# A change to a kernel

A Trainium2 kernel in Tile for eight cores. Each change is traced through the code before it is run; then its result is given, and at the end why.

## The inputs

From the reference program:

~~~python
kernel_name = 'mk_conv_attn_hybrid_d2_conv_nchw256_r2_5fb6e2'
~~~

The reference program's inputs, by name, type and shape, before any split over the cores:

~~~text
x: bfloat16 [8, 128, 32, 32]
L0_conv_bn_gamma: bfloat16 [128]
L0_conv_bn_beta: bfloat16 [128]
L0_conv_bn_mean: bfloat16 [128]
L0_conv_bn_var: bfloat16 [128]
L0_conv_dw_w: bfloat16 [128]
L0_conv_pw_w: bfloat16 [384, 128]
L0_conv_out_w: bfloat16 [128, 128]
L0_conv_out_b: bfloat16 [128]
L1_attn_w_qkv: bfloat16 [384, 128]
L1_attn_w_proj: bfloat16 [128, 128]
L1_attn_qn_w: bfloat16 [2]
L1_attn_kn_w: bfloat16 [2]
L1_ffn_Wr: bfloat16 [128, 8]
L1_ffn_br: bfloat16 [8]
L1_ffn_W1: bfloat16 [8, 128, 128]
L1_ffn_b1: bfloat16 [8, 128]
L1_ffn_g1: bfloat16 [8, 128]
L1_ffn_be1: bfloat16 [8, 128]
L1_ffn_m1: bfloat16 [8, 128]
L1_ffn_v1: bfloat16 [8, 128]
L1_ffn_W2: bfloat16 [8, 128, 128]
L1_ffn_b2: bfloat16 [8, 128]
L1_ffn_g2: bfloat16 [8, 128]
L1_ffn_be2: bfloat16 [8, 128]
L1_ffn_m2: bfloat16 [8, 128]
L1_ffn_v2: bfloat16 [8, 128]
L1_ffn_Wo: bfloat16 [8, 128, 128]
L1_ffn_bo: bfloat16 [8, 128]
~~~

## The kernel

This version passes the check below.

~~~python
import ml_dtypes
import numpy as np
from concourse import mybir
F32 = mybir.dt.float32
BF = mybir.dt.bfloat16
ALU = mybir.AluOpType
ACTF = mybir.ActivationFunctionType
AX = mybir.AxisListType
NB = 8
GROUPS = [list(range(8))]
RING = (3, 3)
def input_shard_spec():
    return {"x": (("core_a", "core_b", "hbm"), None, None, None)}
def _consts():
    p = np.arange(128)
    ident = np.eye(128)
    qmask = ((p[:, None] % 32) // 2 == np.arange(16)[None, :]) * 1.0
    onehot = (p[:, None] // 32 == np.arange(4)[None, :]) * 1.0
    j = np.arange(64)
    m1 = (64 + j[None, :] >= p[:, None]) * 1.0
    m0 = (j[None, :] >= (p[:, None] % 64)) * 1.0
    a = np.concatenate([ident, qmask, onehot, m0, m1], axis=1)
    kt = np.arange(8)
    sel = ((p % 32)[:, None, None] == 4 * kt[None, :, None] + (p // 32)[None, None, :]) * 1.0
    pk = np.where((p >= 32) & (p < 40), p - 32, p)
    sel8 = np.broadcast_to((pk[:, None, None] == kt[None, :, None]), (128, 8, 128)) * 1.0
    return (
        a.astype(ml_dtypes.bfloat16),
        sel.reshape(128, 1024).astype(ml_dtypes.bfloat16),
        sel8.reshape(128, 1024).astype(ml_dtypes.bfloat16),
        sel8[:8].reshape(8, 1024).astype(np.float32),
    )
def kernel(tc, ins, outs):
    nc = tc.nc
    V, S, PE, G = nc.vector, nc.scalar, nc.tensor, nc.gpsimd
    ca, csel, csel8, csel8f = _consts()
    d_ca = nc.inline_tensor(ca, name="k_ca")
    d_sel = nc.inline_tensor(csel, name="k_sel")
    d_sel8 = nc.inline_tensor(csel8, name="k_sel8")
    d_sel8f = nc.inline_tensor(csel8f, name="k_sel8f")
    d_r = [nc.dram_tensor("r_bounce%d" % i, [4, 32, 128], BF) for i in range(NB)]
    d_w = [nc.dram_tensor("w_bounce%d" % i, [8, 128], BF) for i in range(NB)]
    x = ins["x"]
    out = outs[0].rearrange("b c h w -> c b (h w)")
    with (
        tc.sbuf_pool(name="const", bufs=1) as cp,
        tc.sbuf_pool(name="work", bufs=2) as wp,
        tc.sbuf_pool(name="e0", bufs=3) as e0p,
        tc.sbuf_pool(name="eoff", bufs=6) as ep,
        tc.psum_pool(name="sring", bufs=1) as sp,
        tc.psum_pool(name="opool", bufs=1) as op,
        tc.psum_pool(name="misc", bufs=1) as mp,
    ):
        turn = [0]
        def scap():
            return RING[turn[0] % len(RING)]
        def sbank():
            n, i = scap(), turn[0] % len(RING)
            turn[0] += 1
            return sp.tile([128, n, 512], F32, tag="S%d" % i, name="S"), n
        def misc(shape, dt=F32):
            return mp.tile(shape, dt, tag="m", name="m", padded_shape=None)
        x_sb = cp.tile([128, 1024], BF, name="x_sb")
        bnp = cp.tile([128, 5], BF, name="bnp")
        pw_ld = cp.tile([128, 3, 128], BF, name="pw_ld")
        c_a = cp.tile([128, ca.shape[1]], BF, name="c_a")
        bn = [ins["L0_conv_bn_" + k].rearrange("(p o) -> p o", o=1) for k in ("var", "gamma", "beta", "mean")]
        bn.append(ins["L0_conv_dw_w"].rearrange("(p o) -> p o", o=1))
        S.dma_start(out=x_sb[:], in_=x.rearrange("b c h w -> (b c) (h w)"))
        nc.sync.dma_start(out=bnp[:, 0:1], in_=bn[0])
        G.dma_start(out=bnp[:, 1:2], in_=bn[1])
        nc.sync.dma_start(out=pw_ld[:], in_=ins["L0_conv_pw_w"].rearrange("(a p) c -> p a c", p=128))
        S.dma_start(out=bnp[:, 4:5], in_=bn[4])
        G.dma_start(out=bnp[:, 2:3], in_=bn[2])
        nc.sync.dma_start(out=c_a[:], in_=d_ca[:, :])
        S.dma_start(out=bnp[:, 3:4], in_=bn[3])
        sel = cp.tile([128, 8, 128], BF, name="sel")
        G.dma_start(out=sel[:], in_=d_sel[:, :].rearrange("p (a b) -> p a b", a=8))
        wo_ld = cp.tile([128, 2, 128], BF, name="wo_ld")
        nc.sync.dma_start(out=wo_ld[:, 0, :], in_=ins["L0_conv_out_w"][:, :])
        nc.sync.dma_start(out=wo_ld[:, 1, :], in_=ins["L1_attn_w_proj"][:, :])
        pads = cp.tile([128, 128], BF, name="pads")
        V.memset(pads[:], 0.0)
        nc.sync.dma_start(out=pads[0:1, :], in_=ins["L0_conv_out_b"].rearrange("(o p) -> o p", o=1))
        wq_ld = cp.tile([128, 3, 128], BF, name="wq_ld")
        nc.sync.dma_start(out=wq_ld[:], in_=ins["L1_attn_w_qkv"].rearrange("(a p) c -> p a c", p=128))
        sel8 = cp.tile([128, 8, 128], BF, name="sel8")
        nc.sync.dma_start(out=sel8[:], in_=d_sel8[:, :].rearrange("p (a b) -> p a b", a=8))
        qkw = cp.tile([128, 2, 2], BF, name="qkw")
        for i, k in enumerate(("qn", "kn")):
            nc.sync.dma_start(out=qkw[:, i, :], in_=ins[f"L1_attn_{k}_w"][:].partition_broadcast(128))
        wr = cp.tile([128, 8], BF, name="wr")
        nc.sync.dma_start(out=wr[:], in_=ins["L1_ffn_Wr"][:, :])
        brb = cp.tile([128, 8], BF, name="brb")
        nc.sync.dma_start(out=brb[:], in_=ins["L1_ffn_br"][:].partition_broadcast(128))
        bop = cp.tile([128, 128], BF, name="bop")
        V.memset(bop[:], 0.0)
        nc.sync.dma_start(out=bop[0:8, :], in_=ins["L1_ffn_bo"][:, :])
        sel8f = cp.tile([8, 8, 128], F32, name="sel8f")
        nc.sync.dma_start(out=sel8f[:], in_=d_sel8f[:, :].rearrange("p (a b) -> p a b", a=8))
        p8 = cp.tile([8, 10, 128], BF, name="p8")
        for i, k in enumerate(("v1", "v2", "g1", "g2", "b1", "b2", "m1", "m2", "be1", "be2")):
            nc.sync.dma_start(out=p8[:, i, :], in_=ins["L1_ffn_" + k][:, :])
        wl = []
        for k in ("W1", "W2", "Wo"):
            w = cp.tile([128, 8, 128], BF, name="ld_" + k)
            nc.sync.dma_start(out=w[:], in_=ins["L1_ffn_" + k].rearrange("e d h -> d e h"))
            wl.append(w)
        W1l, W2l, Wo = wl
        ident = c_a[:, 0:128]
        qmask = c_a[:, 128:144]
        onehot = c_a[:, 144:148]
        m0 = c_a[:, 148:212]
        m1 = c_a[:, 212:276]
        Kt = cp.tile([128, 1024], BF, name="Kt")
        V6o = cp.tile([128, 8, 64, 6], BF, name="V6o")
        V6d = [cp.tile([128, 4, 16, 6], BF, name=f"V6d{i}") for i in range(3)]
        T = cp.tile([128, 8, 128], F32, name="T")
        wTp = [cp.tile([128, 128], BF, name=f"wTp{i}") for i in range(2)]
        G.memset(V6o[:], 1.0)
        for i in range(3):
            G.memset(V6d[i][:], 0.0)
            G.memset(V6d[i][0:64, :, 0:8, 2:3], 1.0)
            G.memset(V6d[i][64:128, :, 8:16, 2:3], 1.0)
            G.memset(V6d[i][:, :, :, 5:6], 1.0)
        for i in range(2):
            G.memset(wTp[i][:], 0.0)
        eps5 = cp.tile([128, 1], F32, name="eps5")
        V.memset(eps5[:], 1e-5)
        eps6 = cp.tile([128, 1], F32, name="eps6")
        V.memset(eps6[:], 1e-6)
        eps3 = cp.tile([128, 1], F32, name="eps3")
        V.memset(eps3[:], 1e-3)
        S.preload_act_table_set("natural_log_exp_and_others")
        def rsqrt(out_ap, in_ap, eps, shape, scale=1.0):
            n = in_ap.shape[0]
            tmp = wp.tile(shape, F32, tag="rs%d" % shape[1], name="rs")
            S.activation(tmp[0:n], in_ap, ACTF.Ln, bias=eps[0:n], scale=scale)
            S.activation(out_ap, tmp[0:n], ACTF.Exp, scale=-0.5)
        bnf = cp.tile([128, 8], F32, name="bnf")
        rsqrt(bnf[:, 0:1], bnp[:, 0:1], eps5, [128, 1])
        V.tensor_tensor(bnf[:, 1:2], bnp[:, 1:2], bnp[:, 4:5], ALU.mult)
        V.tensor_tensor(bnf[:, 2:3], bnf[:, 0:1], bnf[:, 1:2], ALU.mult)
        V.tensor_tensor(bnf[:, 3:4], bnp[:, 3:4], bnf[:, 2:3], ALU.mult)
        V.tensor_tensor(bnf[:, 4:5], bnp[:, 2:3], bnp[:, 4:5], ALU.mult)
        V.tensor_tensor(bnf[:, 5:6], bnf[:, 4:5], bnf[:, 3:4], ALU.subtract)
        xn = cp.tile([128, 1024], BF, name="xn")
        V.tensor_scalar(xn[:], x_sb[:], bnf[:, 2:3], bnf[:, 5:6], ALU.mult, ALU.add)
        pwT = cp.tile([128, 4, 3, 32], BF, name="pwT")
        tp = misc([128, 3, 128], BF)
        for a in range(3):
            PE.transpose(tp[:, a, :], pw_ld[:, a, :], ident)
        V.tensor_copy(pwT[:].rearrange("p n k c -> p (n k c)"), tp[:].rearrange("p a c -> p (a c)"))
        Q0 = cp.tile([128, 1024], BF, name="Q0")
        K0 = cp.tile([128, 1024], BF, name="K0")
        V0 = cp.tile([128, 8, 128], BF, name="V0")
        pw3 = cp.tile([128, 3, 128], BF, name="pw3")
        for kind in range(3):
            V.tensor_copy(pw3[:, kind, :].rearrange("p (n c) -> p n c", n=4), pwT[:, :, kind, :])
        for kind, dst in ((1, K0), (0, Q0)):
            ps, _ = sbank()
            for h in range(2):
                PE.matmul(ps[:, h, :], lhsT=pw3[:, kind, :], rhs=xn[:, 512 * h : 512 * h + 512], start=True, stop=True)
            (S.copy if kind == 1 else V.tensor_copy)(dst[:].rearrange("p (a b) -> p a b", a=2), ps[:, 0:2, :])
        ps, _ = sbank()
        for t in range(8):
            PE.matmul(ps[:, t // 4, 128 * (t % 4) : 128 * (t % 4) + 128], lhsT=xn[:, 128 * t : 128 * t + 128], rhs=pw3[:, 2, :], start=True, stop=True)
        S.copy(V0[:].rearrange("p (a b) c -> p a (b c)", a=2), ps[:, 0:2, :])
        wqkvT = cp.tile([128, 384], BF, name="wqkvT")
        woT = cp.tile([128, 2, 128], BF, name="woT")
        def late_weights():
            tp = misc([128, 2, 128], BF)
            for a in range(2):
                PE.transpose(tp[:, a, :], wo_ld[:, a, :], ident)
            S.copy(woT[:], tp[:])
            tp = misc([128, 3, 128], BF)
            for a in range(3):
                PE.transpose(tp[:, a, :], wq_ld[:, a, :], ident)
            S.copy(wqkvT[:], tp[:].rearrange("p a c -> p (a c)"))
        qmw = cp.tile([128, 16], F32, name="qmw")
        zero = cp.tile([128, 384], BF, name="zero")
        G.memset(zero[:], 0.0)
        def make_qmw():
            prod = cp.tile([128, 2], F32, name="qkprod")
            V.tensor_tensor(prod[:], qkw[:, 0, :], qkw[:, 1, :], ALU.mult)
            par = cp.tile([128, 2], F32, name="par")
            V.tensor_reduce(par[:], ident.rearrange("p (a d) -> p d a", d=2), AX.X, ALU.add)
            V.tensor_tensor(par[:], par[:], prod[:], ALU.mult)
            col = cp.tile([128, 1], F32, name="qcol")
            V.tensor_reduce(col[:], par[:], AX.X, ALU.add)
            V.tensor_scalar(qmw[:], qmask, col[:], float(1.0 / np.sqrt(2.0)), ALU.mult, ALU.mult)
            G.tensor_copy(qmx[:], qmw[:, :, None].to_broadcast([128, 16, 128]))
        qmx = cp.tile([128, 16, 128], BF, name="qmx")
        W1s = cp.tile([128, 8, 128], BF, name="W1s")
        W2s = cp.tile([128, 8, 128], BF, name="W2s")
        shc = cp.tile([128, 2, 8], F32, name="shc")
        def fold_ffn():
            sc = cp.tile([8, 2, 128], F32, name="ffsc")
            sh = cp.tile([8, 2, 128], BF, name="ffsh")
            tmp = cp.tile([8, 2, 128], F32, name="fftmp")
            rsqrt(sc[:].rearrange("p a b -> p (a b)"), p8[:, 0:2, :].rearrange("p a b -> p (a b)"), eps3, [8, 256])
            V.tensor_tensor(sc[:], sc[:], p8[:, 2:4, :], ALU.mult)
            V.tensor_tensor(tmp[:], p8[:, 4:6, :], p8[:, 6:8, :], ALU.subtract)
            V.tensor_tensor(tmp[:], tmp[:], sc[:], ALU.mult)
            V.tensor_tensor(tmp[:], tmp[:], p8[:, 8:10, :], ALU.add)
            yield
            for l, (Wl, Ws) in enumerate(((W1l, W1s), (W2l, W2s))):
                for hf in range(2):
                    yield
                    ps = misc([128, 4, 128])
                    for e in range(4):
                        PE.matmul(ps[:, e, :], lhsT=sel8f[:, 4 * hf + e, :], rhs=sc[:, l, :], start=True, stop=True)
                    V.tensor_tensor(Ws[:, 4 * hf : 4 * hf + 4, :], Wl[:, 4 * hf : 4 * hf + 4, :], ps[:], ALU.mult)
            ps = misc([128, 2, 8])
            for l in range(2):
                PE.matmul(ps[:, l, :], lhsT=tmp[:, l, :], rhs=sel8f[:, :, 0], start=True, stop=True)
            V.tensor_copy(shc[:], ps[:])
        INV = float(1.0 / np.sqrt(32.0))
        units0 = [(n, h) for h in range(2) for n in range(4)]
        E0s = {}
        def qk0(b, lo, cnt):
            q = slice(128 * b, 128 * b + 128)
            ps, _ = sbank()
            us = units0[lo : lo + cnt]
            for i in range(4):
                for u, (n, h) in enumerate(us):
                    r = slice(32 * n, 32 * n + 32)
                    kt = 4 * h + i
                    PE.matmul(ps[:, u, 128 * i : 128 * i + 128], lhsT=K0[r, 128 * kt : 128 * kt + 128], rhs=Q0[r, q], start=True, stop=True)
            return ps
        def exp0(b, lo, cnt, ps):
            if lo == 0:
                E0s[b] = e0p.tile([128, 8, 512], BF, tag="E0", name="E0")
            S.activation(E0s[b][:, lo : lo + cnt, :], ps[:, 0:cnt, :], ACTF.Exp, scale=INV)
        def L0(b, early):
            E0 = E0s[b]
            D = misc([128, 128])
            for u, (n, h) in enumerate(units0):
                for i in range(4):
                    kt = 4 * h + i
                    PE.matmul(D[:, 32 * n + 4 * kt : 32 * n + 4 * kt + 4], lhsT=E0[:, u, 128 * i : 128 * i + 128], rhs=onehot, start=True, stop=True)
            yield
            R = wp.tile([128, 128], BF, tag="R", name="R")
            with nc.allow_low_precision(reason="softmax weights are bf16"):
                V.reciprocal(R[:], D[:])
            yield
            tp = misc([128, 128], BF)
            PE.transpose(tp[:], R[:], ident)
            RT = wp.tile([128, 128], BF, tag="RT", name="RT")
            V.tensor_copy(RT[:], tp[:])
            yield
            if early:
                lo = 0
                while lo < 8:
                    ps, cnt = sbank()
                    cnt = min(cnt, 8 - lo)
                    us = units0[lo : lo + cnt]
                    for i in range(4):
                        for u, (n, h) in enumerate(us):
                            r = slice(32 * n, 32 * n + 32)
                            PE.matmul(ps[:, u, 128 * i : 128 * i + 128], lhsT=sel[r, 4 * h + i, :], rhs=RT[r, :], start=True, stop=True)
                    V.tensor_tensor(E0[:, lo : lo + cnt, :], E0[:, lo : lo + cnt, :], ps[:, 0:cnt, :], ALU.mult)
                    lo += cnt
                    yield
            else:
                nc.sync.dma_start(out=d_r[b].rearrange("y k q -> k y q"), in_=RT[:])
                RB = e0p.tile([128, 4, 8, 128], BF, tag="RB", name="RB", bufs=2)
                for yy in range(4):
                    nc.sync.dma_start(
                        out=RB[32 * yy : 32 * yy + 32].rearrange("p n k q -> p (n k q)"),
                        in_=d_r[b][yy].rearrange("k q -> (k q)").partition_broadcast(32),
                    )
                yield
                for h in range(2):
                    E4 = E0[:, 4 * h : 4 * h + 4, :].rearrange("p n (i q) -> p n i q", i=4)
                    V.tensor_tensor(E4, E4, RB[:, :, 4 * h : 4 * h + 4, :], ALU.mult)
                    yield
            O = misc([128, 4, 32])
            for n in range(4):
                for kt in range(8):
                    PE.matmul(
                        O[:, n, :], lhsT=E0[:, 4 * (kt // 4) + n, 128 * (kt % 4) : 128 * (kt % 4) + 128], rhs=V0[:, kt, 32 * n : 32 * n + 32],
                        start=(kt == 0), stop=(kt == 7),
                    )
            Os = wp.tile([128, 128], BF, tag="Os", name="Os")
            V.tensor_copy(Os[:], O[:].rearrange("p n c -> p (n c)"))
            yield
            tp = misc([128, 128], BF)
            PE.transpose(tp[:], Os[:], ident)
            OTs = wp.tile([128, 128], BF, tag="OTs", name="OTs")
            V.tensor_copy(OTs[:], tp[:])
            yield
            return OTs
        def layernorm(src, dst, tag):
            st = wp.tile([128, 6], F32, tag="st" + tag, name="st")
            mv = wp.tile([128, 2], F32, tag="mv" + tag, name="mv")
            V.bn_stats(st[:], src)
            V.bn_aggr(mv[:], st[:])
            rstd = wp.tile([128, 1], F32, tag="rstd" + tag, name="rstd")
            rsqrt(rstd[:], mv[:, 1:2], eps5, [128, 1])
            if dst is not None:
                V.tensor_copy(dst, src)
                src = dst
            y = wp.tile([128, 128], BF, tag=tag, name="lny")
            V.tensor_scalar(y[:], src, mv[:, 0:1], rstd[:], ALU.subtract, ALU.mult)
            yield
            tp = misc([128, 128], BF)
            PE.transpose(tp[:], y[:], ident)
            yT = wp.tile([128, 128], BF, tag=tag + "T", name="lnyT")
            V.tensor_copy(yT[:], tp[:])
            yield
            return yT
        Qms, sts = {}, {}
        def prep(b, OTs):
            q = slice(128 * b, 128 * b + 128)
            t = misc([128, 128])
            PE.matmul(t[:], lhsT=x_sb[:, q], rhs=ident, start=True, stop=False)
            PE.matmul(t[:], lhsT=sel8[:, 0, :], rhs=pads[:], start=False, stop=False)
            PE.matmul(t[:], lhsT=OTs[:], rhs=woT[:, 0, :], start=False, stop=True)
            yT = yield from layernorm(t[:], T[:, b, :], "ln1")
            qkv = misc([128, 512])
            PE.matmul(qkv[:, 0:384], lhsT=yT[:], rhs=wqkvT[:], start=True, stop=True)
            ydup = wp.tile([128, 2, 64], BF, tag="ydup", name="ydup")
            G.tensor_copy(ydup[:], yT[:, None, 0:64].to_broadcast([128, 2, 64]))
            PE.matmul(qkv[:, 384:512], lhsT=ydup[:].rearrange("p a b -> p (a b)"), rhs=wqkvT[:, 256:384], start=True, stop=True)
            yield
            qk3 = qkv[:, 0:256].rearrange("p (h d) -> p h d", d=2)
            sq = wp.tile([128, 128, 2], F32, tag="sq", name="sq")
            qks = wp.tile([128, 256], F32, tag="qks", name="qks")
            V.tensor_copy(qks[:], qkv[:, 0:256])
            qk3 = qks[:].rearrange("p (h d) -> p h d", d=2)
            vv = wp.tile([128, 2, 128], BF, tag="vv", name="vv")
            V.tensor_copy(vv[:], qkv[:, 256:512].rearrange("p (a b) -> p a b", a=2))
            V.tensor_tensor(sq[:], qk3, qk3, ALU.mult)
            ss = wp.tile([128, 128], F32, tag="ss", name="ss")
            V.tensor_tensor(ss[:], sq[:, :, 0], sq[:, :, 1], ALU.add)
            rr = wp.tile([128, 128], F32, tag="rr", name="rr")
            rsqrt(rr[:], ss[:], eps6, [128, 128], scale=0.5)
            yield
            v4 = vv[:, 0, :].rearrange("p (h d) -> p h d", d=2)
            vd = V6d[b % 3]
            v5 = vv[:, 0, :].rearrange("p (g s d) -> p g s d", g=4, d=2)
            v6 = vv[:, 1, :].rearrange("p (g s d) -> p g s d", g=4, d=2)
            G.tensor_copy(vd[0:64, :, 0:8, 0:2], v5[0:64, :, 0:8, :])
            G.tensor_copy(vd[64:128, :, 8:16, 0:2], v6[64:128, :, 8:16, :])
            G.tensor_copy(vd[:].rearrange("p g s c -> p (g s) c")[:, :, 3:5], v4)
            G.tensor_copy(V6o[:, b, :, 0:2], v4)
            G.tensor_copy(V6o[:, b, :, 3:5], v4)
            qkn = wp.tile([128, 256], BF, tag="qkn", name="qkn")
            V.tensor_tensor(
                qkn[:].rearrange("p (h d) -> p h d", d=2), qk3, rr[:, :, None].to_broadcast([128, 128, 2]), ALU.mult
            )
            yield
            tp = misc([128, 2, 128], BF)
            PE.transpose(tp[:, 0, :], qkn[:, 0:128], ident)
            PE.transpose(tp[:, 1, :], qkn[:, 128:256], ident)
            qT = wp.tile([128, 128], BF, tag="qT", name="qT")
            V.tensor_copy(qT[:], tp[:, 0, :])
            V.tensor_copy(Kt[:, q], tp[:, 1, :])
            Qm = wp.tile([128, 16, 128], BF, tag="Qm", name="Qm", bufs=3)
            V.tensor_tensor(Qm[:], qT[:, None, :].to_broadcast([128, 16, 128]), qmx[:], ALU.mult)
            Qms[b] = Qm
            yield
        def front(b, early=False):
            OTs = yield from L0(b, early)
            if b == 0:
                late_weights()
                make_qmw()
                yield
            yield from prep(b, OTs)
        ctx = {}
        def groups():
            for b in range(NB):
                a0, a1 = list(range(4)), list(range(8))
                off = [(kt, j, g) for kt in range(b) for j in range(4) for g in range(4)]
                seq = []
                cap = yield ("begin", b, None)
                while a0 or a1:
                    if cap == 2 and a0 or not a1:
                        us, a0 = a0[:2], a0[2:]
                        kind = "a0"
                    else:
                        us, a1 = a1[:cap], a1[cap:]
                        kind = "a1"
                    cap = yield (kind, b, us)
                while off:
                    us, off = off[:cap], off[cap:]
                    cap = yield ("off", b, us)
        def qk(kind, b, us):
            kd = 128 * b
            Qm = Qms[b]
            ps, _ = sbank()
            for i, u in enumerate(us):
                if kind == "a0":
                    r = slice(32 * u, 32 * u + 32)
                    for half in range(2):
                        PE.matmul(
                            ps[64 * half : 64 * half + 64, i, :], lhsT=Kt[r, kd : kd + 64],
                            rhs=Qm[r, 8 * half : 8 * half + 8, 0:64], start=True, stop=True,
                            tile_position=(32 * u, 64 * half), skip_group_check=True,
                        )
                elif kind == "a1":
                    g, jj = u % 4, u // 4
                    r = slice(32 * g, 32 * g + 32)
                    PE.matmul(ps[:, i, :], lhsT=Kt[r, kd : kd + 128], rhs=Qm[r, 8 * jj : 8 * jj + 8, 64:128], start=True, stop=True)
                else:
                    kt, j, g = u
                    r = slice(32 * g, 32 * g + 32)
                    PE.matmul(ps[:, i, :], lhsT=Kt[r, 128 * kt : 128 * kt + 128], rhs=Qm[r, 4 * j : 4 * j + 4, :], start=True, stop=True)
            return ps
        def begin(b):
            Ed = wp.tile([128, 2, 4, 8, 128], BF, tag="Ed", name="Ed")
            ctx[b] = [None, Ed, 0]
        def exps(kind, b, us, ps):
            Ed = ctx[b][1]
            n = len(us)
            if kind == "a0":
                Ea = wp.tile([128, 2, 512], BF, tag="Ea", name="Ea")
                S.activation(Ea[:, 0:n, :], ps[:, 0:n, :], ACTF.Exp)
                with tc.high_priority(offset=2000):
                    for jj in range(2):
                        V.tensor_tensor(
                            Ed[:, jj, us[0] : us[0] + n, :, 0:64].rearrange("p g s q -> p (g s) q"),
                            Ea[:, 0:n, :].rearrange("p g (s q) -> p (g s) q", q=64),
                            m0[:, None, :].to_broadcast([128, 8 * n, 64]), ALU.mult,
                        )
                return None
            if kind == "a1":
                eu = Ed[:].rearrange("p j g s q -> p (j g) s q")
                dst = eu[:, us[0] : us[0] + n, :, 64:128].rearrange("p u s q -> p (u s) q")
                S.activation(dst, ps[:, 0:n, :].rearrange("p u (s q) -> p (u s) q", q=64), ACTF.Exp)
                with tc.high_priority(offset=2000):
                    V.tensor_tensor(dst, dst, m1[:, None, :].to_broadcast([128, 8 * n, 64]), ALU.mult)
                return None
            E = ep.tile([128, 3, 512], BF, tag="E", name="E")
            S.activation(E[:, 0:n, :], ps[:, 0:n, :], ACTF.Exp)
            return E
        def zero_o(b):
            o = op.tile([128, 64, 6], F32, tag="o", name="o")
            PE.matmul(o[:].rearrange("p h c -> p (h c)"), lhsT=zero[:, 0:128], rhs=zero[:], start=True, stop=False, skip_group_check=True)
            ctx[b][0] = o
        def pvs(kind, b, us, E):
            o, Ed, _ = ctx[b]
            if kind != "off":
                ctx[b][2] += len(us)
                if ctx[b][2] == 12:
                    for s in range(16):
                        for g in range(4):
                            h = 16 * g + s
                            PE.matmul(o[:, h, :], lhsT=Ed[:, s // 8, g, s % 8, :], rhs=V6d[b % 3][:, g, s, :], start=False, stop=False, skip_group_check=True)
                return
            for i, (kt, j, g) in enumerate(us):
                for k in range(4):
                    h = 16 * g + 4 * j + k
                    PE.matmul(o[:, h, :], lhsT=E[:, i, 128 * k : 128 * k + 128], rhs=V6o[:, kt, h, :], start=False, stop=False, skip_group_check=True)
        def evac(b):
            o = ctx[b][0]
            osb = wp.tile([128, 64, 3], F32, tag="osb", name="osb", bufs=4)
            V.tensor_copy(osb[0:64], o[0:64, :, 0:3])
            V.tensor_copy(osb[64:128], o[64:128, :, 3:6])
            return osb
        def mid(b, osb):
            rc = wp.tile([128, 64], F32, tag="rc", name="rc")
            V.reciprocal(rc[:], osb[:, :, 2])
            y = wp.tile([128, 64, 2], BF, tag="y", name="y")
            V.tensor_tensor(y[:], osb[:, :, 0:2], rc[:, :, None].to_broadcast([128, 64, 2]), ALU.mult)
            yield
            tp = misc([128, 128], BF)
            PE.transpose(tp[:], y[:].rearrange("p h d -> p (h d)"), ident)
            yT = wp.tile([128, 128], BF, tag="yT", name="yT")
            V.tensor_copy(yT[:], tp[:])
            pr = misc([128, 128])
            PE.matmul(pr[:], lhsT=yT[:], rhs=woT[:, 1, :], start=True, stop=True)
            V.tensor_tensor(T[:, b, :], T[:, b, :], pr[:], ALU.add)
            yield
            t2b = wp.tile([128, 128], BF, tag="t2b", name="t2b", bufs=3)
            G.tensor_copy(t2b[:], T[:, b, :])
            lT = yield from layernorm(T[:, b, :], None, "ln2")
            lg = misc([128, 8])
            PE.matmul(lg[:], lhsT=lT[:], rhs=wr[:], start=True, stop=True)
            lgs = wp.tile([128, 8], F32, tag="lgs", name="lgs")
            V.tensor_copy(lgs[:], lg[:])
            lga = wp.tile([128, 8, 8], F32, tag="lga", name="lga")
            with tc.collective(replica_groups=GROUPS, shared_outs=[lga[:]], sems=1, stream="lg") as cc:
                inc = cc.remote_dma_broadcast_einops(lga[:], lgs[:], remote_sem=cc.sems[0], repeat="R p f -> S p R f")
                cc.wait_inc(cc.sems[0], inc, acquire=[lga[:]])
            yield
            h1 = wp.tile([128, 8, 128], BF, tag="h1", name="h1")
            h2 = wp.tile([128, 8, 128], BF, tag="h2", name="h2")
            for l, (Ws, src, dst) in enumerate(((W1s, None, h1), (W2s, h1, h2))):
                for hf in range(2):
                    ps = misc([128, 4, 128])
                    for e in range(4):
                        ee = 4 * hf + e
                        PE.matmul(ps[:, e, :], lhsT=Ws[:, ee, :], rhs=(lT[:] if src is None else src[:, ee, :]), start=True, stop=True)
                    for e in range(4):
                        ee = 4 * hf + e
                        V.tensor_scalar(dst[:, ee, :], ps[:, e, :], shc[:, l, ee : ee + 1], 0.0, ALU.add, ALU.max)
                    yield
            gs = wp.tile([128, 8], F32, tag="gs", name="gs")
            V.tensor_reduce(gs[:], lga[:].rearrange("p r e -> p e r"), AX.X, ALU.add)
            V.scalar_tensor_tensor(gs[:], gs[:], 0.125, brb[:], ALU.mult, ALU.add)
            gm = wp.tile([128, 4], F32, tag="gm", name="gm")
            V.tensor_reduce(gm[:, 0:1], gs[:], AX.X, ALU.max, negate=True)
            ge = wp.tile([128, 8], F32, tag="ge", name="ge")
            S.activation(ge[:], gs[:], ACTF.Exp, bias=gm[:, 0:1])
            yield
            V.tensor_reduce(gm[:, 1:2], ge[:], AX.X, ALU.add)
            V.reciprocal(gm[:, 2:3], gm[:, 1:2])
            gw = wp.tile([128, 8], BF, tag="gw", name="gw")
            V.tensor_scalar(gw[:], ge[:], gm[:, 2:3], None, ALU.mult)
            tp = misc([128, 128], BF)
            PE.transpose(tp[0:8, :], gw[:], ident)
            wT = wTp[b % 2]
            V.tensor_copy(wT[0:8, :], tp[0:8, :])
            yield
            if b < NB - 1:
                nc.sync.dma_start(out=d_w[b][:, :], in_=wT[0:8, :])
                wB = wp.tile([128, 8, 128], BF, tag="wB", name="wB")
                nc.sync.dma_start(out=wB[:].rearrange("p e t -> p (e t)"), in_=d_w[b].rearrange("e t -> (e t)").partition_broadcast(128))
                yield
                V.tensor_tensor(h2[:], h2[:], wB[:], ALU.mult)
                yield
            else:
                for hf in range(2):
                    ps = misc([128, 4, 128])
                    for e in range(4):
                        PE.matmul(ps[:, e, :], lhsT=sel8[:, 4 * hf + e, :], rhs=wT[:], start=True, stop=True)
                    V.tensor_tensor(h2[:, 4 * hf : 4 * hf + 4, :], h2[:, 4 * hf : 4 * hf + 4, :], ps[:], ALU.mult)
                    yield
            ps = misc([128, 128])
            PE.matmul(ps[:], lhsT=t2b[:], rhs=ident, start=True, stop=False)
            PE.matmul(ps[:], lhsT=bop[:], rhs=wT[:], start=False, stop=False)
            for e in range(8):
                PE.matmul(ps[:], lhsT=Wo[:, e, :], rhs=h2[:, e, :], start=False, stop=(e == 7))
            fin = wp.tile([128, 128], BF, tag="fin", name="fin")
            V.tensor_copy(fin[:], ps[:])
            fa = wp.tile([128, 8, 128], BF, tag="fa", name="fa")
            with tc.collective(replica_groups=GROUPS, shared_outs=[fa[:]], sems=1, stream="fin") as cc:
                inc = cc.remote_dma_broadcast_einops(fa[:], fin[:], remote_sem=cc.sems[0], repeat="R p f -> S p R f")
                cc.wait_inc(cc.sems[0], inc, acquire=[fa[:]])
            nc.sync.dma_start(out=out[:, :, 128 * b : 128 * b + 128], in_=fa[:])
            yield
        fq = {}
        mq = []
        cur = [0]
        def adv(it):
            it[1] = max(1, it[1] - 1)
            try:
                next(it[0])
                return True
            except StopIteration:
                return False
        def run_f(b):
            while b in fq:
                if not adv(fq[b]):
                    del fq[b]
        def run_m(name=None):
            while mq and (name is None or any(it[2] == name for it in mq)):
                if not adv(mq[0]):
                    mq.pop(0)
        def step():
            for b in sorted(fq):
                if b <= cur[0] + 2 or not mq:
                    if not adv(fq[b]):
                        del fq[b]
                    return
            if mq:
                if not adv(mq[0]):
                    mq.pop(0)
        FS, MS = 14, 16
        mq.append([fold_ffn(), 6, "fold"])
        l0q = [b for b in range(NB)]
        def l0_exps(b):
            lo = 0
            while lo < 8:
                cnt = min(scap(), 8 - lo)
                with tc.high_priority(offset=4000):
                    ps = qk0(b, lo, cnt)
                exp0(b, lo, cnt, ps)
                lo += cnt
            fq[b] = [front(b, b == 0), FS]
            l0q.remove(b)
        l0_exps(0)
        l0_exps(1)
        while 0 in fq:
            for b in (0, 1):
                if b in fq and not adv(fq[b]):
                    del fq[b]
        l0_exps(2)
        run_f(1)
        stream = groups()
        pend = []
        hist = []
        total = {b: 5 + (16 * b * 2 + 4) // 5 for b in range(NB)}
        left = [sum(total.values())]
        started, over = [False], [False]
        l0_wait, gap = [], [0]
        def fill():
            while not over[0] and len(pend) < 2:
                if l0_wait and gap[0] >= 1:
                    gap[0] = 0
                    b, lo = l0_wait[0]
                    cnt = min(scap(), 8 - lo)
                    with tc.high_priority(offset=4000):
                        ps = qk0(b, lo, cnt)
                    pend.append(("L0", b, (lo, cnt), ps))
                    l0_wait[0][1] += cnt
                    if l0_wait[0][1] >= 8:
                        l0_wait.pop(0)
                    continue
                gap[0] += 1
                try:
                    kind, b, us = stream.send(scap()) if started[0] else next(stream)
                    started[0] = True
                    if kind == "begin":
                        run_f(b)
                        begin(b)
                        if b + 3 < NB:
                            l0_wait.append([b + 3, 0])
                        continue
                except StopIteration:
                    over[0] = True
                    break
                with tc.high_priority(offset=4000):
                    ps = qk(kind, b, us)
                pend.append((kind, b, us, ps))
        def flush(hist):
            for k2, b2, us2, E2 in hist:
                if ctx[b2][0] is None:
                    if b2 > 0:
                        finish(b2 - 1)
                    zero_o(b2)
                pvs(k2, b2, us2, E2)
        def finish(b):
            with tc.high_priority(offset=4000):
                osb = evac(b)
            mq.append([mid(b, osb), MS, "m%d" % b])
        fill()
        seen = -1
        while pend:
            kind, b, us, ps = pend.pop(0)
            if kind == "L0":
                exp0(b, us[0], us[1], ps)
                if us[0] + us[1] == 8:
                    fq[b] = [front(b, False), FS]
                fill()
                continue
            if b != seen:
                seen, bleft = b, total[b]
            cur[0] = b
            E = exps(kind, b, us, ps)
            fill()
            flush(hist)
            hist = [(kind, b, us, E)]
            urgent = sum(it[1] for k, it in fq.items() if k <= b + 2)
            every = sum(it[1] for it in fq.values()) + sum(it[1] for it in mq) + MS * max(0, 6 - b)
            n = max(-(-urgent * 4 // (3 * max(1, bleft))), -(-every // max(1, left[0])))
            if b <= 2:
                n = max(n, 4)
            bleft -= 1
            left[0] -= 1
            for _ in range(n):
                step()
        flush(hist)
        finish(NB - 1)
        run_m()
~~~

## The check

Each version is built for the chip and then run in the instruction-level simulator with its race detector on. The run must end, and the outputs must be finite and agree with the reference within bounds. A version can fail by a data race, a semaphore race, a deadlock, NaN or inf, wrong values, a read of memory that it has not written, or a refusal by the build. The simulator fills memory that was never written with NaN and refuses most reads of bytes that still belong to an earlier tile. Tile gives a tile its slot at its first write; tiles of one tag take their slots in the order in which the code first writes them, while other ready work may be reordered; a deadlock over slots is found when the kernel is built. The race detector takes semaphore waits and drains, with what follows from them, as order. Queue order serves between TensorE's matmuls and transposes, except in the row-tile case below; on another engine it does not order a compute instruction's write after an earlier compute instruction's read, whatever the distance. It also counts as data races, when nothing orders them, two engines on one PSUM bank and 32-partition quadrant, reads included; two matmuls from different row tiles of one tiling mode into one bank and quadrant; and two Pool instructions in which different Q7 cores both read or both write the same 16 partitions, the cores being counted from each operand's start partition. A wait on an engine's compute instruction covers its earlier compute instructions. Most reads of SBUF or PSUM bytes last written under another tensor's name are refused, padding included.

## Change 1, to the kernel above

~~~diff
--- before.py
+++ after.py
@@ -8,7 +8,7 @@
 AX = mybir.AxisListType
 NB = 8
 GROUPS = [list(range(8))]
-RING = (3, 3)
+RING = (3, 2)
 def input_shard_spec():
     return {"x": (("core_a", "core_b", "hbm"), None, None, None)}
 def _consts():
@@ -46,10 +46,10 @@
         tc.sbuf_pool(name="const", bufs=1) as cp,
         tc.sbuf_pool(name="work", bufs=2) as wp,
         tc.sbuf_pool(name="e0", bufs=3) as e0p,
-        tc.sbuf_pool(name="eoff", bufs=6) as ep,
+        tc.sbuf_pool(name="eoff", bufs=4) as ep,
         tc.psum_pool(name="sring", bufs=1) as sp,
         tc.psum_pool(name="opool", bufs=1) as op,
-        tc.psum_pool(name="misc", bufs=1) as mp,
+        tc.psum_pool(name="misc", bufs=2) as mp,
     ):
         turn = [0]
         def scap():
~~~

### Trace

**1. Hunks.**
- `RING = (3, 2)`: tag `S1` shrinks from three banks to two; `scap()` now alternates 3, 2, so every group size taken from it changes.
- `eoff` bufs 6 to 4: fewer slots for tag `E`, `[128, 3, 512]` BF.
- `misc` bufs 1 to 2: tag `m` gets a second bank.

**2. PSUM space.** `S0` is 3 × 2048 B, `S1` is 2 × 2048 B, `o` is 64·6·4 = 1536 B padded to one bank, and `m` has two banks. 3+2+1+2 = 8, the eight banks the Trainium skill gives on its PSUM page. SBUF falls by 2 × 3072 B.

**3. Does any use index bank 2 of a two-bank tile?** The K0, Q0 and V0 tiles use turns 0, 1, 2 with n = 3, 2, 3, and touch only `ps[:, 0:2, :]` or `t // 4` in {0, 1}. The early branch takes `ps, cnt = sbank()` and clips by `min(cnt, 8 - lo)`. `l0_exps` and `fill` read `scap()` directly before `qk0`, whose `sbank()` uses the same turn.

**4. Can the cap sent to `groups()` go stale?** `stream.send(scap())` resumes the generator, which slices with that value and yields; `qk` then calls `sbank()` with no turn between. On "begin" the sent value goes unused: `continue` follows, and a possible L0 tile takes a turn before a fresh `scap()` is sent. `run_f(b)` could take a turn only in the early branch, finished for b=0 before `fill`. Caps match.

**5. Groups by hand.** From cap 3, with no L0 tile between: a1 0–2, a0 0–1, a1 3–5, a0 2–3, a1 6–7. That is five groups and 12 units, so `ctx[b][2] == 12` is met exactly. With L0 tiles alternating (`gap[0] >= 1`), the stream may hold one parity: at cap 2, a0, a0, then a1, six groups at most; at cap 3, a1 3, 3, 2, then a0 in twos through `or not a1`. `Ea` holds two and a0 never takes more. Slices stay contiguous, so `us[0] : us[0] + n` is right. Off groups take at most three, within `E`'s three.

**6. L0 in flight.** On cap 3 it takes 3, 3, 2; on cap 2 four tiles of two. Both end at 8, so `us[0] + us[1] == 8` adds the front. Four alternations after begin(b) end long before begin(b+3), so `Qms[b]` exists.

**7. Can a changed pace let `front(b+3)` overwrite `V6d[b % 3]` before the diagonal matmuls of b are traced?** `step` allows k > cur+2 only when `mq` is empty. At b=0, four steps a group: front(2) needs 15, fold six. Six groups give 24 steps, so front(3) gets about three, while its V6d copies come after about 12. The diagonal of 0 is traced in the first `flush` of b=1, ahead of that trip's steps. At b=1, front(3) and m0 take about 32 steps, eight groups, and the V6d copies need 12 more; the diagonal is out by group seven. At b=2, m1 holds it back likewise. Later blocks have m(b-1) queued from the flush of their own first group.

**8. Pacing constants.** `total` is 5 + (32b+4)//5, an average cap of 2.5, which fits 3, 2; the divisors are guarded by `max(1, ...)`. Leftovers are drained by `run_m()`.

**9. Slots of `E`.** `exps` of group k writes E_k, then `flush(hist)` reads E_(k-1): two are live in code order, four exist. High-priority `qk` can run ahead only while S0 or S1 is free, and does not hold an `E`. `zero_o` waits on `evac(b-1)`, which needs earlier `pvs` and one of the four `osb` slots. No cycle.

Qm(5) may be traced before the last qk of block 2. Its write then waits for that slot; nothing traced before those qk's needs its result, so other ready work continues.

**10. Banks and row tiles.** In `qk0`, a0, a1 and off, unit i owns bank i, so one bank sees one row tile per tile; reuse follows the exp that read it. Misc accumulation groups each stay in one tile, so a `start=True` in the other misc bank leaves their bits alone: the skill's PSUM page gives the zero region as one bank. The second slot only loosens order; each reuse still waits for its reader.

**11. Weighing.** No fault was found. The riskiest new access is the off or a1 group written to two-bank `S1`, closed by `return RING[turn[0] % len(RING)]` read at the same turn as `sbank`. The remaining doubt is scheduling around slots. The forecast is a pass.

Verdict before the run: it passes the check (chance of passing: 88 in 100).

### Result

The version read memory that it had not written, or went out of bounds.

~~~text
concourse.bass_interp.WorkerFailure: Worker process crashed during simulation: 1 (exit code 1), 2 (exit code 1), 3 (exit code 1), 4 (exit code 1), 5 (exit code 1), 6 (exit code 1), 7 (exit code 1), 8 (exit code 1)
Worker 1 raised RuntimeError: Attempt to read data for sbuf tensor woT_241 (id: 44) accessed memory that's uninitialized
(The other workers' errors are in this exception's `raised`, and on stderr.)
~~~

## Trying a fix

Each worker crashed; worker 1 names `woT`, read uninitialized. Only `late_weights()` writes it, and `front(0)` calls that after `L0(0)`; `prep` reads `woT[:, 0, :]`. The loop `for b in (0, 1)` advances both fronts in turn. `L0(1)` has 3+1+2+2 = 8 yields, so `prep(1)` begins at advance nine. `L0(0)` has 3 + tiles + 2. With `RING = (3, 3)` three tiles also gave eight, and `front(0)` goes first. With `(3, 2)`, turns 0-2 go to K0, Q0 and V0, and 3-10 to eight score tiles; the early branch starts at turn 11 with 2, 3, 2, 1, four tiles. `late_weights()` slips to advance ten, after the read. A repair must trace `late_weights()`, which also makes `wqkvT`, before either `prep`, whatever the ring; the head of `front(0)` does, and both helpers go there.

~~~diff
--- before.py
+++ after.py
@@ -363,9 +363,8 @@
             yield
         def front(b, early=False):
-            OTs = yield from L0(b, early)
             if b == 0:
                 late_weights()
                 make_qmw()
-                yield
+            OTs = yield from L0(b, early)
             yield from prep(b, OTs)
         ctx = {}
~~~

The first advance of `front(0)` now traces the writes of `woT`, `wqkvT` and `qmx` before anything in `front(1)`. No tile is added, so PSUM stays at eight banks. The transposes take misc slots ahead of `D`, but wait only for loads and their own copies. `prep(1)` may start one advance before `prep(0)`; they use different `V6d`, `T` and `Kt` parts, and two work slots serve two fronts. A hidden scheduling fault after this point is the main risk. Chance of passing: 87 in 100.

The patched version passed the check.

The pass confirms the order fault and that the rest of the change holds in the check; it was not run on a chip. The patch cures the fault and keeps every hunk of the change. It gives up tracing the weight transposes behind block 0's softmax. Just before `while 0 in fq:` would serve as well. "wait only for loads and their own copies" is false: with two `m` slots, the `wq_ld` transposes, in the third `m` tile, also wait for the `pwT` copy.

## Why change 1 failed

The rule that decides the case lies behind the message: a read needs a write that is earlier in code order. Tile orders a read after the writes traced before it, and here none had been, so nothing made the matmul wait. A chip would be harmed (not run): the code lets block 1's projection use whatever bytes lie in the weight tile.

The trace in hindsight. No step ran `while 0 in fq:` with its two generators. Step 3 read the early branch's `ps, cnt = sbank()` and `min(cnt, 8 - lo)` only as a question of bank indices. Step 4 noted that the early branch was "finished for b=0 before `fill`", but did not ask what front 1 does meanwhile. It was assumed that a different tile count changes sizes only. Each tile also ends in `yield`, so it changes how many advances pass before `late_weights()`.

Step 3 already had turns 0, 1 and 2. Continuing the count to turn 11, and asking who writes `woT` before `prep(1)`, would have shown the failure. The patched version makes that answer independent of the count.

Step 1 is false where it says that every group size taken from `scap()` changes: on even turns `scap()` still returns 3. This does not bear on the failure.

To carry over. When a change alters a tile count inside a generator that yields per tile, recount the yields of every generator interleaved with it, and check that each shared tile is still written in code order before another generator reads it.
